# A change to a kernel

A Trainium2 kernel in raw Bass. Each change is traced through the code before it is run; then its result is given, and at the end why.

## The inputs

From the reference program:

~~~python
kernel_name = 'mk_flamingo_gated_d2_seqx_r4_4aa9a5'
~~~

The reference program's inputs, by name, type and shape:

~~~text
x: float32 [16, 256, 256]
ctx_768: float32 [16, 256, 192]
mask_BxS2_bk0: bool [16, 256]
g_xattn: float32 [2]
g_ffn: float32 [2]
L0_xattn_ln_x_g: float32 [192]
L0_xattn_ln_x_b: float32 [192]
L0_xattn_ln_l_g: float32 [256]
L0_xattn_ln_l_b: float32 [256]
L0_xattn_qn_g: float32 [64]
L0_xattn_kn_g: float32 [64]
L0_xattn_Wq: float32 [256, 256]
L0_xattn_Wkv: float32 [512, 192]
L0_xattn_Wlkv: float32 [512, 256]
L0_xattn_Wo: float32 [256, 256]
L0_xattn_bo: float32 [256]
L0_ffn_Wg: float32 [8, 256]
L0_ffn_W1: float32 [8, 352, 256]
L0_ffn_W2: float32 [8, 352, 256]
L0_ffn_W3: float32 [8, 256, 352]
L0_ffn_Ws1: float32 [352, 256]
L0_ffn_Ws2: float32 [352, 256]
L0_ffn_Ws3: float32 [256, 352]
L1_xattn_Wq: float32 [256, 256]
L1_xattn_bq: float32 [256]
L1_xattn_Wk: float32 [192, 256]
L1_xattn_bk: float32 [256]
L1_xattn_Wv: float32 [192, 256]
L1_xattn_bv: float32 [256]
L1_ffn_w_red: float32 [256, 16]
L1_ffn_wg: float32 [8, 16]
L1_ffn_W1: float32 [8, 256, 512]
L1_ffn_b1: float32 [8, 512]
L1_ffn_W2: float32 [8, 512, 256]
L1_ffn_b2: float32 [8, 256]
~~~

## The kernel

This version passes the check below. Parts that the changes do not touch are left out, as marked.

~~~python
import numpy as np
import concourse.bass as bass
from concourse import mybir
from contextlib import ExitStack
F32 = mybir.dt.float32
F16 = mybir.dt.float16
I32 = mybir.dt.int32
U8 = mybir.dt.uint8
ALU = mybir.AluOpType
ACT = mybir.ActivationFunctionType
AX = mybir.AxisListType
ds = bass.ds
P = 128
B, S, C = 16, 256, 256
DC = 192
H, D = 4, 64
T = S // P
KC = C // P
NT = B * T
NTOK = B * S
E = 8
# ... lines 22 to 36 left out
class Chain:
    def __init__(self, eng, sem, base=0):
        self.eng, self.sem, self.base, self.n = eng, sem, base, 0
    def link(self, ins):
        self.mark(ins)
        self.wait()
    def mark(self, ins):
        self.n += 1
        ins.then_inc(self.sem, 1)
    def wait(self):
        self.eng.wait_ge(self.sem, self.base + self.n)
# ... lines 48 to 54 left out
def program(nc, a, out):
    root = ExitStack()
    with root:
        def sb(name, shape, dt=F32, ctx=root):
            return ctx.enter_context(nc.sbuf_tensor(name, shape, dt))
        def sem(name, ctx=root):
            return ctx.enter_context(nc.semaphore(name))
# ... lines 62 to 67 left out
        g["XR"] = sb("residual", [P, NT, C])
# ... lines 69 to 71 left out
        g["headsel"] = sb("head_select", [P, 2])
# ... lines 73 to 84 left out
        g["carried"], g["carried_v"], g["carried_a"] = sem("carried_pool"), sem("carried_dve"), sem("carried_act")
# ... lines 86 to 108 left out
def phase_constants(nc, a, g):
    with ExitStack() as c:
        sem = lambda n: phase_semaphore(nc, g, n)
        filled, chosen, gates_in, gates_done = sem("c_filled"), sem("c_chosen"), sem("c_gates_in"), sem("c_gates_done")
        graw = c.enter_context(nc.sbuf_tensor("gates_raw", [P, 4], F32))
        with nc.Block() as block:
# ... lines 115 to 123 left out
            def _(v):
# ... lines 125 to 128 left out
                v.memset(g["headsel"][:], 0.0).then_inc(filled, 1)
                v.wait_ge(filled, 1)
                v.memset(g["headsel"][0:D, 0:1], 1.0)
                v.memset(g["padding"][:, NUMBER:NUMBER + 1], float(NTOK))
                v.memset(g["headsel"][D:P, 1:2], 1.0)
# ... lines 134 to 147 left out
class Weights:
    def __init__(self, nc, g, a, c, layer):
# ... lines 150 to 161 left out
        sem = lambda n: phase_semaphore(nc, g, f"w{layer}_{n}")
        self.landed = [sem(f"landed{p}") for p in range(2)]
# ... lines 164 to 173 left out
    def load(self, sp, j, q):
        sp.wait_ge(self.low_done, count(j - 1))
        inner = F0 if self.layer == 0 else F1
        sp.dma_start(self.stage1[q][:], self.first_rows[ds(j * P, P), :]).then_inc(self.landed[q], 16)
        for row, rows, _, place in self.second[q]:
            sp.dma_start(self.stage2[q][0:rows, place * C:(place + 1) * C],
                         self.second_rows[ds((j - q) * (inner // 2) + row, rows), :]).then_inc(self.landed[q], 16)
    def high(self, act, j, q):
        loads = 1 + len(self.second[q])
        act.wait_ge(self.landed[q], (j - q) * (8 * loads) + 16 * loads)
        act.sem_inc(self.g["carried_a"], 1)
# ... lines 185 to 192 left out
def count(value):
    return max(value, 0) if isinstance(value, int) else value
def within(i, n):
    return not isinstance(i, int) or 0 <= i < n
# ... lines 197 to 205 left out
class Route:
    def __init__(self, nc, g, c, tag, K, SL, PR, RUN, rows, wg):
        self.nc, self.g, self.K, self.SL, self.PR, self.RUN, self.rows, self.wg = nc, g, K, SL, PR, RUN, rows, wg
        sb = lambda n, s, d=F32: c.enter_context(nc.sbuf_tensor(f"{tag}_{n}", s, d))
        sem = lambda n: phase_semaphore(nc, g, f"{tag}_{n}")
        self.mv = sb("mean_var", [P, T, 2])
        self.st = sb("stats", [P, T, 6])
# ... lines 213 to 230 left out
        self.z_ready = sem("z_ready")
        self.z_turned = sem("z_turned")
        if K == 1:
            self.number = sb("token_numbers", [P, T])
# ... lines 235 to 240 stand in the diff
        self.prefix_ready = sem("prefix_ready")
        self.idx_ready = sem("idx_ready")
        self.scattered = [sem(f"scattered{p}") for p in range(2)]
        self.stored = [sem(f"stored{p}") for p in range(2)]
# ... lines 245 to 249 left out
    def pool_rstd(self, pool, n):
        ch = Chain(pool, self.pool_step, n * 2)
        pool.wait_ge(self.stats_ready, n + 1)
        ch.link(pool.tensor_tensor(self.rstd[:], self.mv[:, :, 1], self.g["epst"][:, 0:T], ALU.add))
        ch.mark(pool.tensor_tensor(self.rstd[:], self.rstd[:], self.g["mhalf"][:, 0:T], ALU.pow))
        ch.wait()
        pool.sem_inc(self.rstd_ready, 1)
    def vector_stats(self, v, n, x):
        ch = Chain(v, self.stat_step, n * T)
        v.sem_inc(self.g["carried_v"], 1)
        for t in range(T):
            ch.mark(v.bn_stats(self.st[:, t, :], x[:, t, :]))
        ch.wait()
        v.sem_inc(self.g["carried_v"], 1)
        for t in range(T):
            ins = v.bn_aggr(self.mv[:, t, :], self.st[:, t, :])
# ... lines 266 to 290 left out
    def pe_prefix(self, pe, n, bank):
        pe.wait_ge(self.assigned_ready, n + 1)
        g = self.g
        pe.matmul(bank[:, 0, :], g["triu"][:], self.A[:, 0, :], start=True, stop=True)
        pe.matmul(bank[:, 1, :], g["triu"][:], self.A[:, 1, :], start=True, stop=False)
        pe.matmul(bank[:, 1, :], g["ones"][:], self.A[:, 0, :], start=False, stop=True)
        pe.matmul(bank[:, 2, :], g["ones"][:], self.A[:, 0, :], start=True, stop=False)
        pe.matmul(bank[:, 2, :], g["ones"][:], self.A[:, 1, :], start=False, stop=True).then_inc(self.prefix_ready, 1)
    def act_exp(self, act, n):
        act.wait_ge(self.shifted_ready, n + 1)
        act.activation(self.ex[:], self.d[:], ACT.Exp).then_inc(self.exp_ready, 1)
    def vector_choose(self, v, n, p, logits, beside=None):
        ch = Chain(v, self.step, n * self.steps)
        bc = lambda x: x.unsqueeze(2).to_broadcast([P, T, E])
        def link(ins):
            ch.mark(ins)
            if beside:
                beside(ch.n - 1)
# ... lines 309 to 314 stand in the diff
            link(v.tensor_tensor(self.eq[:], src[:], bc(self.m[k][:]), ALU.is_equal))
            link(v.tensor_tensor(self.eq[:], self.eq[:], self.g["reviota"][:], ALU.mult))
            link(v.tensor_reduce(self.best[:], self.eq[:], AX.X, ALU.max))
            link(v.tensor_tensor(self.oh[k][:], self.eq[:], bc(self.best[:]), ALU.is_equal))
            if k == 0 and self.K == 2:
                link(v.scalar_tensor_tensor(self.work[:], self.oh[0][:], -BIG, self.L[:], ALU.mult, ALU.add))
                src = self.work
        if self.K == 2:
            ch.link(v.tensor_tensor(self.A[:], self.oh[0][:], self.oh[1][:], ALU.add))
        else:
            link(v.tensor_copy(self.A[:], self.oh[0][:]))
        v.sem_inc(self.assigned_ready, 1)
        ch.mark(v.tensor_tensor(self.d[:, :, 0:E], self.L[:], bc(self.m[0][:]), ALU.subtract))
        ch.mark(v.tensor_tensor(self.d[:, :, E], self.m[self.K - 1][:], self.m[0][:], ALU.subtract))
        ch.wait()
        v.sem_inc(self.shifted_ready, 1)
        assert ch.n == self.chosen_steps, ch.n
    def vector_slots(self, v, n, p, prefix):
        ch = Chain(v, self.step, n * self.steps)
        ch.n = self.chosen_steps
        v.wait_ge(self.exp_ready, n + 1)
        ch.link(v.tensor_reduce(self.sum[:], self.ex[:, :, 0:E], AX.X, ALU.add))
        ch.link(v.reciprocal(self.sum[:], self.sum[:]))
        if self.K == 1:
            ch.mark(v.tensor_scalar(self.z[p][:, :, SCALE], self.sum[:], self.g["gate"][:, 3:4], None, ALU.mult))
            ch.mark(v.tensor_copy(self.z[p][:, :, NUMBER], self.number[:]))
            ch.mark(v.tensor_scalar(self.number[:], self.number[:], float(S), None, ALU.add))
        else:
            ch.mark(v.tensor_copy(self.PR[:, ds(n * T, T), 0], self.sum[:]))
            ch.mark(v.tensor_tensor(self.PR[:, ds(n * T, T), 1], self.sum[:], self.ex[:, :, E], ALU.mult))
        v.wait_ge(self.prefix_ready, n + 1)
        ch.link(v.tensor_tensor(self.pos[:], prefix[:, 0:T, :], self.RUN[:].unsqueeze(1).to_broadcast([P, T, E]), ALU.add))
        ch.mark(v.tensor_tensor(self.RUN[:], self.RUN[:], prefix[:, T, :], ALU.add))
        for k in range(self.K):
            ch.link(v.tensor_tensor(self.eq[:], self.oh[k][:], self.pos[:], ALU.mult))
            ch.link(v.tensor_reduce(self.slf[:, :, k], self.eq[:], AX.X, ALU.add))
        if self.K == 2:
            ch.mark(v.tensor_copy(self.SL[:, ds(n * T, T), :], self.slf[:]))
        ch.link(v.tensor_copy(self.idx[p][:].rearrange("p k t -> p t k"), self.slf[:]))
        v.sem_inc(self.idx_ready, 1)
        assert ch.n == self.steps, ch.n
    def act_tokens(self, act, n, p):
        act.wait_ge(self.scattered[p], count((n - p) * (8 * T)))
        act.wait_ge(self.stats_ready, n + 1)
        act.sem_inc(self.g["carried_a"], 1)
        act.activation(self.z[p][:, :, TOKEN:TOKEN + C], self.g["XR"][:, ds(n * T, T), :], ACT.Copy).then_inc(self.tokens_copied, 1)
    def pool_scatter(self, pool, n, p):
        if self.K == 1:
            pool.wait_ge(self.tokens_copied, n + 1)
        pool.wait_ge(self.idx_ready, n + 1)
        pool.sem_inc(self.g["carried"], 1)
# ... lines 366 to 374 left out
class Table:
    def __init__(self, nc, g, c, layer, space):
# ... lines 377 to 380 left out
        sem = lambda n: phase_semaphore(nc, g, f"t{layer}_{n}")
# ... lines 382 to 389 left out
        self.after, self.part, self.more = take(self.routed, E1), take(self.routed, E1), take(E, NT)
        self.tiota, self.tf, self.jiota, self.jf = take(tiles, dt=I32), take(tiles), take(NT, dt=I32), take(NT)
        self.cnt, self.nt, self.before, self.base, self.steps = take(E), take(E), take(E1), take(E1), take(E1)
# ... lines 393 to 404 left out
    def vector_table(self, v):
        RUN, g, tiles, routed, E1, dummy = self.RUN, self.g, self.tiles, self.routed, self.E1, self.dummy
        tf, jf, cnt, more, nt, before, base, steps = self.tf, self.jf, self.cnt, self.more, self.nt, self.before, self.base, self.steps
        after, part, row, ex = self.after, self.part, self.row, self.ex
        ch = Chain(v, self.step)
        tt = v.tensor_tensor
        ch.link(v.tensor_copy(self.runi, RUN[:]))
        v.sem_inc(self.run_ready, 1)
# ... lines 413 to 419 left out
        ch.mark(v.tensor_copy(steps[:, 0:1], base[:, 0:1]))
        ch.mark(tt(steps[:, 1:E1], base[:, 1:E1], base[:, 0:E], ALU.subtract))
        full = [P, routed, E1]
        ch.link(tt(after[:], tf[:, 0:routed].unsqueeze(2).to_broadcast(full), before[:].unsqueeze(1).to_broadcast(full), ALU.is_ge))
        ch.mark(tt(part[:], after[:], steps[:].unsqueeze(1).to_broadcast(full), ALU.mult))
        ch.link(v.tensor_reduce(ex[:, 0:routed], after[:, :, 1:E], AX.X, ALU.add))
        ch.link(v.tensor_reduce(row[:, 0:routed], part[:], AX.X, ALU.add))
        ch.mark(v.scalar_tensor_tensor(row[:, 0:routed], tf[:, 0:routed], float(P), row[:, 0:routed], ALU.mult, ALU.add))
        if self.layer == 0:
            ch.mark(v.tensor_scalar(row[:, routed:tiles], tf[:, routed:tiles], float(P), float(SHARED - P * routed), ALU.mult, ALU.add))
            ch.mark(v.memset(ex[:, routed:tiles], float(E)))
            ch.mark(v.tensor_copy(g["base_steps"][:], steps[:, 0:E]))
        ch.wait()
        ch.mark(v.tensor_copy(g["tabrow"][:, 0:tiles], row[0:1, :]))
# ... lines 434 to 441 left out
def phase_attn0(nc, a, g):
    NS1 = DC - P
    with ExitStack() as c:
        sb = lambda n, s, d=F32: c.enter_context(nc.sbuf_tensor(f"a0_{n}", s, d))
        pb = lambda n: c.enter_context(nc.psum_tensor(f"a0_{n}", [P, 512], F32))
        sem = lambda n: phase_semaphore(nc, g, f"a0_{n}")
# ... lines 448 to 453 left out
        gains, gmax, gneg = sb("gain_rows", [P, 2, D]), sb("gain_bound", [P, 1]), sb("gain_products", [P, D])
        masku, maskf, bias = sb("mask_bytes", [P, B * T], U8), sb("mask_bias", [P, B, T]), sb("latent_bias", [P, 1])
        bo = sb("bo", [P, C])
        cin = [sb(f"ctx_in{p}", [P, T, DC]) for p in range(2)]
        st, mv, r1, r2 = sb("stats", [P, 4, 6]), sb("mean_var", [P, 4, 2]), sb("rstd", [P, 4]), sb("rstd2", [P, 2])
# ... lines 459 to 461 left out
        qs, sq = sb("q_tokens", [P, T * H, D]), sb("q_squares", [P, T * H, D])
        qn = sb("q_norm", [P, T, C])
        ksq = sb("k_squares", [P, 2, 512])
# ... lines 465 to 467 left out
        qTs = [halves(f"q_cols{p}", [P, 2, S]) for p in range(2)]
        kT = sb("k_cols", [P, 2, 2 * S])
        kTs = [halves(f"k_cols{p}", [P, 2, 2 * S]) for p in range(2)]
        va = [sb(f"v_ones{p}", [P, 4, H, D + 1]) for p in range(2)]
        pm = [sb(f"probs{i}", [P, 4, S]) for i in range(2)]
        rs = sb("o_rsum", [P, T, H])
# ... lines 474 to 480 left out
        TA, TB = pb("tail_cols"), pb("tail_rows")
        SC = [pb("scores0"), pb("scores1")]
        O = [pb("out0"), pb("out1")]
        rt = Route(nc, g, c, "r0", 2, g["SL0"], g["PR0"], g["RUN0"], g["z0"], wg)
        weights, table, dummies_padded = Weights(nc, g, a, c, 0), Table(nc, g, c, 0, [x[:].rearrange("p j s -> p (j s)") for x in (pm[0], pm[1], ksq)]), sem("dummies_padded")
        consts_in, consts_ready, const_step = sem("consts_in"), sem("consts_ready"), sem("const_step")
        landed = [sem(f"landed{p}") for p in range(2)]
        s1_stats, s1_rstd, s1_norm, s1_turned, s1_cols = (sem(f"s1_{x}") for x in ("stats", "rstd", "norm", "turned", "cols"))
        v_done, proj_ready, freed_act, freed_dve = sem("v_done"), sem("proj_ready"), sem("proj_freed_act"), sem("proj_freed_dve")
        s1_ksq, s1_ssq, s1_ssk, s1_ss, s1_rq, s1_rr = (sem(f"s1_{x}") for x in ("ksq", "ssq", "ssk", "ss", "rq", "rr"))
        KSUM = TB[:, S:S + 16]
# ... lines 492 to 497 left out
        d0, d1, d2, p1 = sem("dve_step0"), sem("dve_step1"), sem("dve_step2"), sem("pool_step1")
        D0, D1, D2, P1 = 4, 4, 4, 7
        loads = [(cols[:], a["cols0"]), (wq[:], a["wq0"].rearrange("(k p) f -> p k f", p=P)), (wo[:], a["wo0"].rearrange("(k p) f -> p k f", p=P)),
# ... lines 501 to 504 left out
                 (gains[:].rearrange("p k d -> p (k d)"), a["gains"].rearrange("(o n) -> o n", o=1).to_broadcast([P, 2 * D])),
                 (masku[:], a["mask"])]
        n_consts = 16 * len(loads)
        with nc.Block() as block:
            @block.sync
            def _(sp):
                def load(m, p):
                    sp.wait_ge(landed[p], count((m - p) * 16))
                    sp.dma_start(g["XR"][:, ds(m * T, T), :], a["x"][ds(m * S, S), :].rearrange("(t p) c -> p t c", p=P)).then_inc(landed[p], 16)
                    sp.wait_ge(s1_norm, count(m - 1))
                    sp.dma_start(cin[p][:], a["ctx"][ds(m * S, S), :].rearrange("(t p) c -> p t c", p=P)).then_inc(landed[p], 16)
                def store(m, p):
                    sp.wait_ge(rt.z_ready, m + 1)
                    sp.dma_start(g["z0"][ds(m * S + SHARED, S), :].rearrange("(t p) c -> p t c", p=P), rt.z[p][:]).then_inc(rt.stored[p], 16)
# ... lines 519 to 533 left out
                rt.finish(sp, True)
                sp.wait_ge(dummies_padded, 16 * E)
            @block.gpsimd
            def _(pool):
                def rstd(m):
                    ch = Chain(pool, p1, m * P1)
# ... lines 540 to 547 left out
                    pool.sem_inc(s1_rstd, 1)
                    assert ch.n == P1, ch.n
                def squares(m, p):
                    pool.wait_ge(s1_ssk, count(m))
                    for i in range(2):
                        pool.wait_ge(freed_act, 3 * m + 2 + i)
                        ins = pool.tensor_tensor(ksq[:, i, :], kT[:, i, :], kT[:, i, :], ALU.mult)
                    ins.then_inc(s1_ksq, 1)
# ... lines 556 to 563 left out
                def step(n, q):
# ... lines 565 to 568 left out
                    if within(n - 1, B):
                        rt.pool_rstd(pool, n - 1)
# ... lines 571 to 576 left out
                    if within(n - 2, B):
                        rt.pool_scatter(pool, n - 2, q)
                over_batches(pool, -2, step)
            @block.scalar
            def _(act):
# ... lines 582 to 584 left out
                def front_lat_cols(m):
                    act.wait_ge(v_done, count(m))
# ... lines 587 to 607 left out
                def front_k(m, p, i):
                    if i == 0:
                        act.wait_ge(s1_ksq, count(m))
# ... lines 611 to 613 left out
                    act.activation(kTs[p][0][:, i, :], RB[1 - i][:], ACT.Copy, scale=1.0 / WSCALE).then_inc(freed_act, 1)
                def front_q(m, p):
                    act.wait_ge(s1_qturned, m + 1)
                    act.activation(qTs[p][0][:].rearrange("p k s -> p (k s)"), RB[1][:], ACT.Copy, scale=gqk[:, 0:1]).then_inc(s1_qT, 1)
                def exps_of(m, p, i):
                    pair, jt = divmod(i, 4)
# ... lines 620 to 623 left out
                    act.sem_inc(g["carried_a"], 1)
                    for x in range(2):
                        h = 2 * pair + x
                        b = maskf[:, ds(m, 1), jt] if jt < 2 else bias[:, 0:1]
                        act.activation(pm[x][:, jt, :], SC[x][:, 0:S], ACT.Exp, bias=b,
                                       scale=rr[p][:, jt * 4 + h:jt * 4 + h + 1]).then_inc(exps, 1)
# ... lines 630 to 632 left out
                    act.activation(onTs[0][:].rearrange("p k s -> p (k s)"), TA[:], ACT.Copy).then_inc(s2_cols, 1)
                def step(n, q):
                    core, front, tail = within(n, B), within(n + 1, B), within(n - 1, B)
                    if core:
# ... lines 637 to 644 stand in the diff
                        tail_cols(n - 1)
                    if front:
                        front_ctx_cols(n + 1)
                    if core:
                        exps_of(n, q, 2)
                    if front:
                        front_ctx_high(n + 1)
# ... lines 652 to 657 stand in the diff
                        front_k(n + 1, 1 - q, 0)
                    if core:
                        exps_of(n, q, 4)
                    if front:
                        front_k(n + 1, 1 - q, 1)
                    if core:
                        exps_of(n, q, 5)
                        exps_of(n, q, 6)
                    if tail:
                        rt.act_cols(act, n - 1, TA[:].rearrange("p (k s) -> p k s", k=KC))
                    if core:
# ... lines 669 to 671 left out
                    if front:
# ... lines 673 to 678 left out
            def _(v):
# ... lines 680 to 683 left out
                def constants():
                    v.wait_ge(consts_in, n_consts)
                    ch = Chain(v, const_step)
                    ch.link(v.tensor_scalar(gate64[:], g["gate"][:, 0:1], 1.0 / WSCALE, None, ALU.mult))
                    ch.link(v.scalar_tensor_tensor(gqk[:], gqk[:], D ** -0.5, knraw[:], ALU.mult, ALU.mult))
                    ch.link(v.tensor_tensor(gneg[:], gains[:, 0, :], gains[:, 1, :], ALU.mult))
                    ch.link(v.tensor_reduce(gmax[:], gneg[:], AX.X, ALU.max, apply_absolute_value=True))
                    ch.link(v.tensor_scalar(bias[:], gmax[:], -(D ** 0.5), None, ALU.mult))
                    ch.link(v.tensor_copy(maskf[:].rearrange("p b t -> p (b t)"), masku[:]))
                    ch.link(v.tensor_scalar(maskf[:], maskf[:], BIG, -BIG, ALU.mult, ALU.add))
                    ch.link(v.tensor_scalar(maskf[:], maskf[:], bias[:, 0:1], None, ALU.add))
                    ch.link(v.tensor_scalar(bo[:], bo[:], g["gate"][:, 0:1], None, ALU.mult))
                    for p in range(2):
                        ch.mark(v.memset(va[p][:, :, :, D:D + 1], 1.0))
# ... lines 698 to 711 stand in the diff
                    ins.then_inc(s1_stats, 1)
                def pre_norm(m, p):
                    v.wait_ge(s1_turned, count(2 * m))
                    v.wait_ge(s1_rstd, m + 1)
                    x = XRTile(g["XR"], m)
                    for t in range(T):
                        v.tensor_scalar(xn[:, t, :], x[:, t, :], mv[:, t, 0:1], r1[:, t:t + 1], ALU.subtract, ALU.mult)
                        ins = v.tensor_scalar(cn[:, t, :], cin[p][:, t, :], mv[:, 2 + t, 0:1], r1[:, 2 + t:3 + t], ALU.subtract, ALU.mult)
                    ins.then_inc(s1_norm, 1)
                def front_lat_low(m):
                    v.wait_ge(s1_high, 2 * m + 1)
                    v.tensor_tensor(lTs[1][:], lT[:], lTs[0][:], ALU.subtract).then_inc(s1_low, 1)
                def front_ctx_low(m):
                    v.wait_ge(s1_high, 2 * m + 2)
                    for k, (o, w) in enumerate(CTX_CHUNKS):
                        ins = v.tensor_tensor(cTs[1][0:w, k, :], cT[0:w, k, :], cTs[0][0:w, k, :], ALU.subtract)
                    ins.then_inc(s1_low, 1)
                def front_k_low(m, p, i):
                    v.wait_ge(freed_act, 3 * m + 2 + i)
                    v.tensor_tensor(kTs[p][1][:, i, :], kT[:, i, :], kTs[p][0][:, i, :], ALU.subtract).then_inc(k_low, 1)
                def front_q_low(m, p):
                    v.wait_ge(s1_qT, m + 1)
                    v.scalar_tensor_tensor(qTs[p][1][:].rearrange("p k s -> p (k s)"), RB[1][:], gqk[:, 0:1],
                                           qTs[p][0][:].rearrange("p k s -> p (k s)"), ALU.mult, ALU.subtract).then_inc(q_low, 1)
                def tail_o_low(m):
                    v.wait_ge(s2_cols, m + 1)
                    v.tensor_tensor(onTs[1][:].rearrange("p k s -> p (k s)"), TA[:], onTs[0][:].rearrange("p k s -> p (k s)"), ALU.subtract).then_inc(o_low, 1)
                def front_squares(m, p):
                    ch = chains["front1"] = Chain(v, d1, m * D1)
# ... lines 741 to 744 left out
                    ch.mark(v.tensor_scalar(ss[:, 0:8], ss[:, 0:8], 1.0 / D, 1e-16, ALU.mult, ALU.max))
                    ch.wait()
                    v.sem_inc(s1_ssq, 1)
                def front_v(m, p, i):
                    v.tensor_scalar(va[p][:, 2 * i:2 * i + 2, :, 0:D].rearrange("p j h d -> p (j h) d"),
                                    RB[1 - i][:].rearrange("p (x d) -> p x d", d=D), 1.0 / WSCALE, None, ALU.mult).then_inc(freed_dve, 1)
                def front_sums(m):
                    ch = chains["front1"]
                    v.wait_ge(s1_rr, count(m))
                    ch.link(v.tensor_scalar(ss[:, 8:24], KSUM, 1.0 / D, 1e-16, ALU.mult, ALU.max))
                    v.sem_inc(s1_ss, 1)
                    assert ch.n == D1, ch.n
                def front_qn(m):
                    v.wait_ge(s1_qturned, count(m))
# ... lines 759 to 771 stand in the diff
                                              rs[:, t, :].unsqueeze(2).to_broadcast([P, H, D]), ALU.mult)
                    ins.then_inc(s2_on, 1)
                def tail_x1(m):
                    ch = chains["tail"]
                    xr = g["XR"][:, ds(m * T, T), :]
                    v.wait_ge(s2_wo, m + 1)
                    ch.link(v.scalar_tensor_tensor(xo[:], TB[:].rearrange("p (t c) -> p t c", t=T), gate64[:, 0:1], xr, ALU.mult, ALU.add))
                    ch.link(v.tensor_tensor(xr, xo[:], bo[:].unsqueeze(1).to_broadcast([P, T, C]), ALU.add))
                    assert ch.n == D2, ch.n
                    rt.vector_stats(v, m, XRTile(g["XR"], m))
                def step(n, q):
                    front, tail = within(n + 1, B), within(n - 1, B)
# ... lines 784 to 803 stand in the diff
                        front_squares(n + 1, 1 - q)
                    if tail:
                        tail_x1(m)
                    if front:
# ... lines 808 to 810 left out
                    if tail:
                        rt.vector_z(v, m, 1 - q, XRTile(g["XR"], m), True)
                    if front:
                        front_k_low(n + 1, 1 - q, 1)
                        front_qn(n + 1)
                        v.wait_ge(pv, count(8 * n))
# ... lines 817 to 830 stand in the diff
            @block.tensor
            def _(pe):
                pe.wait_ge(consts_in, n_consts)
# ... lines 834 to 869 left out
                def project_v_ctx(m):
                    pe.wait_ge(freed_act, 3 * m + 2)
                    for t in range(T):
                        for k, (o, r) in enumerate(CTX_CHUNKS):
                            for x, w in PASSES:
# ... lines 875 to 894 stand in the diff
                    for i in range(2):
                        for t in range(T):
                            ins = pe.transpose(RB[1][:, i * S + t * P:i * S + (t + 1) * P], qn[:, t, i * P:(i + 1) * P], ident[:])
                    ins.then_inc(s1_qturned, 1)
                def score(m, p, i):
                    pair, jt = divmod(i, 4)
                    pe.wait_ge(exps, count(16 * m + 2 * i))
                    if i == 0:
                        pe.wait_ge(q_low, m + 1)
                        pe.wait_ge(k_low, 2 * m + 2)
                    for x, w in PASSES:
                        for half in range(2):
                            lo = half * D
                            ins = pe.matmul(SC[half][:, 0:S], kTs[p][w][lo:lo + D, pair, jt * P:(jt + 1) * P],
                                            qTs[p][x][lo:lo + D, pair, :], start=x + w == 0, stop=x == 1)
                    ins.then_inc(scores, 1)
                def products(m, p, i):
                    pair, jt = divmod(i, 4)
                    if i == 0:
                        pe.wait_ge(freed_dve, 2 * m + 2)
                        pe.wait_ge(s2_on, count(m))
                    pe.wait_ge(exps, 16 * m + 2 * i + 2)
                    for x in range(2):
                        h = 2 * pair + x
                        for t in range(T):
                            ins = pe.matmul(O[t][:, h * (D + 1):(h + 1) * (D + 1)], pm[x][:, jt, t * P:(t + 1) * P], va[p][:, jt, h, :],
                                            start=i + x == 0, stop=i + x == 8)
                    ins.then_inc(pv, 1)
                def turn_o(m):
                    pe.wait_ge(rt.cols_ready, count(m))
                    pe.wait_ge(s2_on, m + 1)
                    for k in range(KC):
                        for t in range(T):
# ... lines 928 to 934 stand in the diff
                            for x, w in PASSES:
                                ins = pe.matmul(TB[:, t * C:(t + 1) * C], onTs[x][:, k, t * P:(t + 1) * P], wos[w][:, k, :],
                                                start=k + x + w == 0, stop=k == KC - 1 and x == 1)
                    ins.then_inc(s2_wo, 1)
                def step(n, q):
                    core, front, tail = within(n, B), within(n + 1, B), within(n - 1, B)
                    m, f = n - 1, n + 1
                    if isinstance(n, int) and n == 0:
                        pe.wait_ge(consts_ready, 2)
                    if core:
# ... lines 945 to 957 stand in the diff
                        project_q(f)
                    if core:
                        score(n, q, 2)
                        products(n, q, 1)
                    if tail:
                        project_o(m)
                    if core:
                        score(n, q, 3)
                        products(n, q, 2)
                    if front:
                        project_k(f, 0)
                    if core:
                        score(n, q, 4)
                        products(n, q, 3)
                    if front:
                        project_k(f, 1)
                    if core:
                        score(n, q, 5)
                        products(n, q, 4)
                    if front:
                        project_v_ctx(f)
                    if core:
                        score(n, q, 6)
                    if tail:
                        rt.pe_turn(pe, m, 1 - q, TA[:].rearrange("p (k s) -> p k s", k=KC))
# ... lines 983 to 1000 stand in the diff
                over_batches(pe, -2, step)
class XRTile:
    def __init__(self, xr, n):
        self.xr, self.n = xr, n
    def __getitem__(self, k):
        _, t, _ = k
        return self.xr[:, ds(self.n * T + t, 1), :].rearrange("p o c -> p (o c)")
# ... lines 1008 to 1010 left out
class TileExperts:
# ... lines 1012 to 1030 left out
    def ahead(self):
        if self.looping:
            self.eng.reg_load(self.register[(self.q + 1) % 4], self.at(self.s + 1))
        elif within(self.s + 1, self.n):
# ... lines 1035 to 1052 left out
def phase_experts(nc, a, g, layer, out=None):
# ... lines 1054 to 1064 left out
    with ExitStack() as c:
        sb = lambda n, s, d=F32: c.enter_context(nc.sbuf_tensor(f"e{layer}_{n}", s, d))
        pb = lambda n: c.enter_context(nc.psum_tensor(f"e{layer}_{n}", [P, 512], F32))
        sem = lambda n: phase_semaphore(nc, g, f"e{layer}_{n}")
        NZ = 4
        NY = 2 if layer == 0 else 4
# ... lines 1071 to 1084 left out
        landed, stored = [sem(f"landed{p}") for p in range(NZ)], [sem(f"stored{p}") for p in range(NY)]
# ... lines 1086 to 1092 left out
        with nc.Block() as block:
            @block.sync
            def _(sp):
                def step(s, q):
                    i, p = s + 3, (q + 3) % NZ
                    if within(i, tiles):
                        r = sp.value_load(g["tabrow"][0:1, ds(i, 1)], min_val=0, max_val=rows - P)
                        sp.wait_ge(turned, count(i - NZ + 1))
                        sp.dma_start(zs[p][:], zd[ds(r, P), 0:C]).then_inc(landed[p], 16)
# ... lines 1102 to 1114 left out
            def _(pool):
                def step(s, q):
                    i, p = s - 2, (q - 2) % NY
                    if within(i, tiles):
                        pool.wait_ge(y_out, i + 1)
                        pool.sem_inc(g["carried"], 1)
# ... lines 1121 to 1125 left out
            def _(pe):
                pe.wait_ge(blank, NH)
                experts = experts_on(pe)
                def step(s, q):
# ... lines 1130 to 1143 left out
                    if within(i, tiles):
                        z = (q + 1) % NZ
                        pe.wait_ge(landed[z], (i - z) * (16 // NZ) + 16)
# ... lines 1147 to 1198 left out
            def _(v):
                def slots_to_results():
                    ch = Chain(v, slot_step)
# ... lines 1202 to 1253 left out
def phase_attn1(nc, a, g):
    with ExitStack() as c:
        sb = lambda n, s, d=F32: c.enter_context(nc.sbuf_tensor(f"a1_{n}", s, d))
        pb = lambda n: c.enter_context(nc.psum_tensor(f"a1_{n}", [P, 512], F32))
        sem = lambda n: phase_semaphore(nc, g, f"a1_{n}")
# ... lines 1259 to 1269 left out
        cin = [sb(f"ctx_in{p}", [P, T, DC]) for p in range(2)]
        st, mv, r1 = sb("stats", [P, T, 6]), sb("mean_var", [P, T, 2]), sb("rstd", [P, T])
# ... lines 1272 to 1280 left out
        SC, PT, O, R = pb("scores"), pb("prob_turn"), pb("out"), pb("route")
        rt = Route(nc, g, c, "r1", 1, None, None, g["RUN1"], g["z1"], wg)
# ... lines 1283 to 1300 left out
        with nc.Block() as block:
            @block.sync
            def _(sp):
# ... lines 1304 to 1306 left out
                def load_ctx(m, p):
                    sp.wait_ge(s1_turned, count(m - 1))
                    sp.dma_start(cin[p][:], a["ctx"][ds(m * S, S), :].rearrange("(t p) c -> p t c", p=P)).then_inc(landed_c[p], 16)
# ... lines 1310 to 1327 left out
                rt.finish(sp, False)
# ... lines 1329 to 1331 left out
            def _(pool):
                pool.iota(numbers[:], pattern=[[P, T]], base=0, channel_multiplier=1).then_inc(numbered, 1)
                def fetch(n, p):
                    pool.wait_ge(slots_ready, n + 1)
                    pool.sem_inc(g["carried"], 1)
# ... lines 1337 to 1339 left out
                def rstd(m):
                    ch = Chain(pool, p1, m * P1)
# ... lines 1342 to 1344 left out
                    pool.sem_inc(s1_rstd, 1)
                    assert ch.n == P1
                def step(n, q):
                    if within(n - 1, B):
                        rt.pool_rstd(pool, n - 1)
# ... lines 1350 to 1358 left out
                    if within(n - 2, B):
                        rt.pool_scatter(pool, n - 2, q)
                over_batches(pool, -4, step, B - 5)
            @block.scalar
            def _(act):
# ... lines 1364 to 1382 left out
                def exps(n):
                    act.wait_ge(p_turned, count(n))
                    act.wait_ge(maxed, n + 1)
                    for t in range(T):
                        ins = act.activation(pm[:, t, :], SC[:, t * S:(t + 1) * S], ACT.Exp, bias=nmax[:, t:t + 1], accum_out=esum[:, t:t + 1])
# ... lines 1388 to 1392 left out
                def step(n, q):
                    core, front, tail = within(n, B), within(n + 1, B), within(n - 1, B)
# ... lines 1395 to 1397 left out
                    if front:
                        columns(n + 1)
                    if core:
                        exps(n)
                    if front:
                        bias_q_or_k(n + 1, 1 - q, 0)
                    if core:
                        prob_columns(n)
                    if within(n - 2, B):
                        rt.act_exp(act, n - 2)
                    if tail:
                        rt.act_cols(act, n - 1, PT[:].rearrange("p (k s) -> p k s", k=KC))
                        rt.act_tokens(act, n - 1, 1 - q)
                    if front:
# ... lines 1412 to 1418 left out
            def _(v):
                v.memset(cT[ONES:ONES + 1, 1, :], 1.0).then_inc(ones_ready, 1)
                chains = {}
                def router_norms():
                    v.wait_ge(numbered, 1)
                    v.tensor_copy(rt.number[:], numbers[:])
                    v.wait_ge(consts_in, n_consts)
                    ch = Chain(v, cstep)
# ... lines 1427 to 1429 left out
                    v.sem_inc(wg_norms, 1)
                    return ch
                def router_joint(ch):
                    v.wait_ge(wg_norms, 2)
                    ch.link(v.tensor_scalar(wg1[:], wg1[:], wnorm[:, 0:1], None, ALU.mult))
                    v.sem_inc(consts_ready, 1)
                    v.wait_ge(wg_turned, 1)
                    ch.link(v.tensor_copy(wgn[:], R[0:16, 0:E]))
                    v.sem_inc(consts_ready, 1)
                    v.wait_ge(wg_turned, 2)
                    ch.link(v.tensor_copy(wg[:].rearrange("p k e -> p (k e)"), R[:, 16:16 + KC * E]))
                    v.sem_inc(consts_ready, 1)
# ... lines 1442 to 1445 left out
                def x2_step(m, p, i):
                    xr = g["XR"][:, ds(m * T, T), :]
                    if i == 0:
                        chains["x2"] = Chain(v, d1, m * D1)
                        v.wait_ge(landed_y[p], (m - p) * 8 + 16)
                        v.wait_ge(gathered[p], (m - p) * 32 + 64)
                    ch, (k, t) = chains["x2"], divmod(i, T)
                    if i in (2, 4, 5):
                        ch.wait()
                    if i < 4:
                        ch.mark(v.scalar_tensor_tensor(ysh[p][:, t, :], yk[p][:, k, t, :], pr[p][:, t, k:k + 1], ysh[p][:, t, :], ALU.mult, ALU.add))
                    elif i == 4:
                        ch.mark(v.scalar_tensor_tensor(xr, ysh[p][:], g["gate"][:, 2:3], xr, ALU.mult, ALU.add))
                    else:
                        if i == 5:
                            v.sem_inc(s1_x2, 1)
                        ch.mark(v.bn_stats(st[:, i - 5, :], XRTile(g["XR"], m)[:, i - 5, :]))
                def x2_mean_var():
                    ch = chains["x2"]
                    ch.wait()
                    v.sem_inc(g["carried_v"], 1)
                    for t in range(T):
                        ins = v.bn_aggr(mv[:, t, :], st[:, t, :])
                    ins.then_inc(s1_stats, 1)
                    assert ch.n == D1, ch.n
                def pre_norm(m):
                    v.wait_ge(s1_turned, count(m))
                    v.wait_ge(s1_rstd, m + 1)
                    x = XRTile(g["XR"], m)
# ... lines 1475 to 1477 left out
                def maxima(n):
                    v.wait_ge(expd, count(n))
                    v.wait_ge(scored, n + 1)
                    v.tensor_reduce(nmax[:], SC[:].rearrange("p (t s) -> p t s", t=T), AX.X, ALU.max, negate=True).then_inc(maxed, 1)
                def scales(n):
                    ch = Chain(v, d2, n * D2)
# ... lines 1484 to 1486 left out
                def x3(m):
                    ch = Chain(v, d2, m * D2)
                    ch.n = 2
                    v.wait_ge(pv, m + 1)
                    xr = XRTile(g["XR"], m)
                    for t in range(T):
                        ch.mark(v.scalar_tensor_tensor(xr[:, t, :], O[:, t * C:(t + 1) * C], rs[:, t:t + 1], xr[:, t, :], ALU.mult, ALU.add))
                    ch.wait()
                    assert ch.n == D2, ch.n
                    rt.vector_stats(v, m, xr)
                def step(n, q):
                    core, front, tail = within(n, B), within(n + 1, B), within(n - 1, B)
# ... lines 1499 to 1532 left out
            def _(pe):
# ... lines 1534 to 1572 left out
                def score(n, p):
                    pe.wait_ge(freed_act, 2 * n + 2)
                    pe.wait_ge(expd, count(n))
                    for t in range(T):
                        for k in range(KC):
                            ins = pe.matmul(SC[:, t * S:(t + 1) * S], qT[p][:, k, t * P:(t + 1) * P], kT[p][:, k, :], start=k == 0, stop=k == KC - 1)
                    ins.then_inc(scored, 1)
                def turn_probs(n):
                    pe.wait_ge(rt.cols_ready, count(n - 1))
# ... lines 1582 to 1586 left out
                def products(n, p):
                    pe.wait_ge(v_tokens, n + 1)
                    pe.wait_ge(p_cols, n + 1)
                    for t in range(T):
                        for j in range(T):
                            ins = pe.matmul(O[:, t * C:(t + 1) * C], pT[:, j, t * P:(t + 1) * P], vt[p][:, j, :], start=j == 0, stop=j == T - 1)
                    ins.then_inc(pv, 1)
                def step(n, q):
                    core, front, tail = within(n, B), within(n + 1, B), within(n - 1, B)
# ... lines 1596 to 1602 left out
                    if within(n - 2, B):
                        pe.wait_ge(rt.idx_ready, count(n - 2))
# ... lines 1605 to 1654 left out
~~~

## The check

Each version is built for the chip and then run in the instruction-level simulator with its race detector on. The run must end, and the outputs must be finite and agree with the reference within bounds. A version can fail by a data race, a semaphore race, a deadlock, NaN or inf, wrong values, a read of memory that it has not written, or a refusal by the build. The simulator fills memory that was never written with NaN and refuses most reads of bytes that still belong to an earlier tile.

## Change 1, to the kernel above

~~~diff
--- before.py
+++ after.py
@@ -235,6 +235,7 @@
             self.tokens_copied = sem("tokens_copied")
         self.cols_ready = sem("cols_ready")
         self.logits_ready = sem("logits_ready")
+        self.logits_copied = sem("logits_copied")
         self.shifted_ready = sem("shifted_ready")
         self.exp_ready = sem("exp_ready")
         self.assigned_ready = sem("assigned_ready")
@@ -309,6 +310,7 @@
             ch.wait()
         v.wait_ge(self.logits_ready, n + 1)
         link(v.tensor_copy(self.L[:], logits))
+        v.sem_inc(self.logits_copied, 1)
         src = self.L
         for k in range(self.K):
             link(v.tensor_reduce(self.m[k][:], src[:], AX.X, ALU.max))
@@ -637,8 +639,6 @@
                         exps_of(n, q, 0)
                     if front:
                         front_lat_high(n + 1)
-                    if within(n - 2, B):
-                        rt.act_exp(act, n - 2)
                     if core:
                         exps_of(n, q, 1)
                     if tail:
@@ -652,6 +652,8 @@
                         front_q_tokens(n + 1)
                     if core:
                         exps_of(n, q, 3)
+                    if within(n - 2, B):
+                        rt.act_exp(act, n - 2)
                     if within(n + 1, weights.parts):
                         weights.high(act, n + 1, 1 - q)
                     if front:
@@ -698,14 +700,18 @@
                     ch.wait()
                     v.sem_inc(consts_ready, 3)
                 chains = {}
-                def pre_stats(m, p):
-                    ch = chains["front"] = Chain(v, d0, m * D0)
-                    v.wait_ge(landed[p], (m - p) * 16 + 32)
-                    x = XRTile(g["XR"], m)
-                    for t in range(T):
-                        ch.mark(v.bn_stats(st[:, 2 + t, :], cin[p][:, t, :]))
-                        ch.mark(v.bn_stats(st[:, t, :], x[:, t, :]))
-                    ch.wait()
+                def pre_stats(m, p, i):
+                    if i == 0:
+                        chains["front"] = Chain(v, d0, m * D0)
+                        v.wait_ge(landed[p], (m - p) * 16 + 32)
+                        v.sem_inc(g["carried_v"], 1)
+                    ch = chains["front"]
+                    if i < 2:
+                        ch.mark(v.bn_stats(st[:, 2 + i, :], cin[p][:, i, :]))
+                    else:
+                        ch.mark(v.bn_stats(st[:, i - 2, :], XRTile(g["XR"], m)[:, i - 2, :]))
+                def pre_mean_var(m):
+                    chains["front"].wait()
                     v.sem_inc(g["carried_v"], 1)
                     for t in range(4):
                         ins = v.bn_aggr(mv[:, t, :], st[:, t, :])
@@ -759,13 +765,14 @@
                     v.wait_ge(s1_rq, m + 1)
                     v.tensor_tensor(qn[:].rearrange("p t (h d) -> p (t h) d", d=D), qs[:], rq[:].unsqueeze(2).to_broadcast([P, 8, D]),
                                     ALU.mult).then_inc(s1_qn, 1)
-                def tail_on(m):
+                ov = [O[t][:, 0:H * (D + 1)].rearrange("p (h e) -> p h e", h=H) for t in range(T)]
+                def tail_rsum(m):
                     ch = chains["tail"] = Chain(v, d2, m * D2)
                     v.wait_ge(pv, 8 * m + 8)
-                    ov = [O[t][:, 0:H * (D + 1)].rearrange("p (h e) -> p h e", h=H) for t in range(T)]
                     for t in range(T):
                         ch.mark(v.reciprocal(rs[:, t, :], ov[t][:, :, D]))
-                    ch.wait()
+                def tail_on(m):
+                    chains["tail"].wait()
                     v.wait_ge(s2_turned, count(m))
                     for t in range(T):
                         ins = v.tensor_tensor(on[:, t, :].rearrange("p (h d) -> p h d", h=H), ov[t][:, :, 0:D],
@@ -784,20 +791,28 @@
                     m = n - 1
                     if isinstance(n, int) and n == -1:
                         split_weights()
-                    if tail:
-                        tail_on(m)
-                    if front:
-                        front_lat_low(n + 1)
+                    def beside(i):
+                        if tail and i == 0:
+                            tail_rsum(m)
+                        elif tail and i == 1:
+                            tail_on(m)
+                        elif front and i == 2:
+                            front_lat_low(n + 1)
+                        elif within(n + 2, B) and 3 <= i < 7:
+                            pre_stats(n + 2, q, i - 3)
+                        elif within(n + 2, B) and i == 7:
+                            pre_mean_var(n + 2)
+                        elif tail and i == 8:
+                            tail_o_low(m)
+                        elif front and i == 9:
+                            front_ctx_low(n + 1)
+                    if within(n - 2, B):
+                        rt.vector_choose(v, n - 2, q, TB[:, 0:T * E].rearrange("p (t e) -> p t e", t=T), beside)
+                    else:
+                        for i in range(10):
+                            beside(i)
                     if isinstance(n, int) and n == B + 1:
                         table.vector_numbers(v)
-                    if within(n - 2, B):
-                        rt.vector_slots(v, n - 2, q, TB[:, 128:128 + (T + 1) * E].rearrange("p (t e) -> p t e", t=T + 1))
-                    if tail:
-                        tail_o_low(m)
-                    if front:
-                        front_ctx_low(n + 1)
-                    if within(n + 2, B):
-                        pre_stats(n + 2, q)
                     if isinstance(n, int) and n == -1:
                         constants()
                     if front:
@@ -817,14 +832,16 @@
                         v.wait_ge(proj_ready, 4 * n + 8)
                         front_v(n + 1, 1 - q, 0)
                         v.wait_ge(s1_ssk, n + 2)
+                        v.wait_ge(rt.prefix_ready, count(n - 1))
                         front_sums(n + 1)
+                    if within(n - 2, B):
+                        rt.vector_slots(v, n - 2, q, TB[:, 128:128 + (T + 1) * E].rearrange("p (t e) -> p t e", t=T + 1))
+                    if front:
+                        v.wait_ge(v_done, n + 2)
+                        front_v(n + 1, 1 - q, 1)
                     if within(n + 1, weights.parts):
                         weights.low(v, n + 1, 1 - q)
-                    if tail:
-                        rt.vector_choose(v, m, 1 - q, TB[:, 0:T * E].rearrange("p (t e) -> p t e", t=T))
-                    if front:
-                        v.wait_ge(v_done, n + 2)
-                        front_v(n + 1, 1 - q, 1)
+                    if front:
                         front_q_low(n + 1, 1 - q)
                 over_batches(v, -2, step)
                 table.vector_table(v)
@@ -875,20 +892,21 @@
                                 ins = pe.matmul(RB[1][:, t * C:(t + 1) * C], cTs[x][0:r, k, t * P:(t + 1) * P], wcs[w][0:r, k, C:2 * C],
                                                 start=k + x + w == 0, stop=k == 1 and x == 1)
                     ins.then_inc(proj_ready, 1)
-                def key_sums(m):
-                    pe.wait_ge(s1_ksq, m + 1)
-                    for jt in range(4):
-                        for i in range(2):
-                            ins = pe.matmul(KSUM[:, jt * 4 + i * 2:jt * 4 + i * 2 + 2], ksq[:, i, jt * P:(jt + 1) * P], g["headsel"][:], start=True, stop=True)
-                    ins.then_inc(s1_ssk, 1)
-                def project_v_lat(m):
+                def project_v_lat_key_sums(m):
                     pe.wait_ge(freed_act, 3 * m + 3)
                     for t in range(T):
                         for k in range(KC):
                             for x, w in PASSES:
                                 ins = pe.matmul(RB[0][:, t * C:(t + 1) * C], lTs[x][:, k, t * P:(t + 1) * P], wls[w][:, k, C:2 * C],
                                                 start=k + x + w == 0, stop=k == KC - 1 and x == 1)
-                    ins.then_inc(v_done, 1)
+                            if t + k == 2:
+                                ins.then_inc(v_done, 1)
+                            if t == 0 and k == 0:
+                                pe.wait_ge(s1_ksq, m + 1)
+                            jt = t * KC + k
+                            for i in range(2):
+                                ins = pe.matmul(KSUM[:, jt * 4 + i * 2:jt * 4 + i * 2 + 2], ksq[:, i, jt * P:(jt + 1) * P], g["headsel"][:], start=True, stop=True)
+                    ins.then_inc(s1_ssk, 1)
                 def turn_q(m):
                     pe.wait_ge(freed_dve, 2 * m + 1)
                     pe.wait_ge(s1_qn, m + 1)
@@ -928,7 +946,7 @@
                             ins = pe.transpose(TA[:, k * S + t * P:k * S + (t + 1) * P], on[:, t, k * P:(k + 1) * P], ident[:])
                     ins.then_inc(s2_turned, 1)
                 def project_o(m):
-                    pe.wait_ge(rt.idx_ready, count(m))
+                    pe.wait_ge(rt.logits_copied, count(m))
                     pe.wait_ge(o_low, m + 1)
                     for t in range(T):
                         for k in range(KC):
@@ -945,13 +963,11 @@
                         score(n, q, 0)
                     if front:
                         turn_ctx(f)
-                    if within(n - 2, B):
-                        rt.pe_prefix(pe, n - 2, TB[:, 128:128 + (T + 1) * E].rearrange("p (t e) -> p t e", t=T + 1))
+                    if core:
+                        score(n, q, 1)
+                        products(n, q, 0)
                     if tail:
                         turn_o(m)
-                    if core:
-                        score(n, q, 1)
-                        products(n, q, 0)
                     if isinstance(n, int) and n == -1:
                         pe.wait_ge(w_low, len(split))
                     if front:
@@ -983,18 +999,21 @@
                     if core:
                         products(n, q, 5)
                     if front:
-                        key_sums(f)
+                        project_v_lat_key_sums(f)
+                    if within(n - 2, B):
+                        rt.pe_prefix(pe, n - 2, TB[:, 128:128 + (T + 1) * E].rearrange("p (t e) -> p t e", t=T + 1))
                     if core:
                         score(n, q, 7)
                     if front:
-                        project_v_lat(f)
+                        turn_q(f)
+                    if core:
+                        products(n, q, 6)
+                    if front:
                         pe.wait_ge(s1_ss, f + 1)
                     if tail:
+                        pe.wait_ge(rt.idx_ready, count(m))
                         rt.pe_logits(pe, m, TB[:, 0:T * E].rearrange("p (t e) -> p t e", t=T))
-                    if front:
-                        turn_q(f)
-                    if core:
-                        products(n, q, 6)
+                    if core:
                         products(n, q, 7)
                     if within(n + 2, B):
                         turn_lat(n + 2)
~~~

### Trace

1. Hunks in order. (a) New semaphore `logits_copied` in `Route`. (b) `vector_choose` increments it after copying TB logits into `L`. (c, d) `act_exp(n-2)` moves from after `exps_of(n,q,0)` to after `exps_of(n,q,3)`. (e) `pre_stats` splits into four calls plus `pre_mean_var`, with one more `carried_v` increment. (f) `tail_on` splits into `tail_rsum` and `tail_on`. (g) The VectorE step runs `vector_choose(n-2)` first, with other work in `beside(i)`. (h) `vector_slots` moves after `front_sums`, which gains a `prefix_ready` wait; `weights.low` moves. (i) `key_sums` merges into `project_v_lat`. (j) `project_o` waits on `logits_copied` instead of `idx_ready`. (k, l) `pe_prefix` moves late, `turn_o` follows `products(n,q,0)`, `turn_q` precedes `pe_logits`, and `pe_logits` gains an `idx_ready` wait.

2. Does `beside` get every index from 0 to 9? `link` does `ch.mark(ins)`, then `beside(ch.n - 1)`, then `ch.wait()`. With K=2 the calls are 1 copy, 6 for k=0 (max, equal, mult, best, one-hot, work) and 5 for k=1. That is 12 calls, i = 0..11, so all ten branches run. Where `n-2` is outside 0..15 (n = -2..1), `for i in range(10): beside(i)` runs them. At n = 17, `tail`, `front` and `within(n+2)` are all false, so nothing is owed.

3. Do the split chains keep their counts? `pre_stats` marks once for each i in 0..3: rows 2 and 3 from `cin`, rows 0 and 1 from XR, four in all, equal to `D0 = 4`. `pre_mean_var` starts with `chains["front"].wait()`. `tail_rsum` marks 2, `tail_on` waits for them before reading `rs`, and `tail_x1` links 2 more: D2 = 4. `ov` holds only access patterns. The landed wait is at i = 0, ahead of all four reads. Counts agree.

4. TB is one bank holding logits 0:16, prefix 128:152, KSUM 256:272 and the whole of `project_o`. The Trainium skill's PSUM page says two engines on one bank and quadrant collide even at different columns, so each neighbouring pair needs an order. TensorE's order in step n is `project_o(n-1)`, `pe_turn(n-1)`, key sums of n+1, `pe_prefix(n-2)`, `pe_logits(n-1)`. VectorE's reads of TB are logits(n-2), `tail_x1(n-1)`, `front_sums(n+1)`, `vector_slots(n-2)`.

5. Can `project_o(n-1)` overwrite logits(n-2) before the copy? It waits `logits_copied >= n-1`. The increment for n-2 is number n-1 and follows `link`, whose `ch.wait()` covers the copy. At n=2 that is value 1 from choose(0); at n=1 `count(0)` is 0 and no logits exist yet; at n=16 it is 15, from choose(14). Reads of KSUM and prefix in step n-1 ended before that step's `pe_logits` or `s1_ss` wait passed. Closed by the new semaphore.

6. Key sums against `tail_x1(n-1)`: `rt.pe_turn(pe, m, ...)` stands before them and transposes the z that `vector_z` makes after x1. Its wait line is left out; key sums already stood after that same call, and `pe_prefix` now follows it as well. At n=17 there is no tail, and x1(15) preceded choose(15), whose `assigned_ready` the prefix awaits.

7. Could VectorE read KSUM while TensorE writes the prefix? `front_sums` is preceded by `s1_ssk >= n+2` and `prefix_ready >= n-1`; prefix(n-2) brings the latter to n-1. Both writers are then done. The next TB writer, `pe_logits`, waits `s1_ss >= n+2` when front holds, and `idx_ready >= n-1`, incremented after the last slots link. At n=2 those are 4 and 1; at n=15 and 16 front is false and `idx_ready` alone covers the slots reads. No overlap remains.

8. Does the merged function signal correctly? With T=KC=2, `t + k == 2` holds only at t=1, k=1, on the last V matmul of RB[0]. `jt = t*KC + k` runs 0,1,2,3, so all 16 KSUM columns are written; the first two writes come after `s1_ksq`. `s1_ssk` sits on the last. The start flags of KSUM act on TB, while the open sum is in RB[0]; the skill's PSUM page limits the clear to the output's bank. No partial sum is lost.

9. Deadlock in a middle step, n=5. VectorE: choose(3) needs logits of step 4. i=0 waits `pv >= 40`, `products(4,7)` of step 4. i=1 needs `turn_o(3)` of step 4. i=2 needs ScalarE's `front_lat_high(6)`, after `exps_of(5,·,0)`. TensorE: score 0, turn_ctx, score 1, then `products(5,0)` wanting `s2_on >= 5`, given by i=1; then `turn_o(4)`. ScalarE's `tail_cols(4)` gives i=8. `project_q` and score 2 free `exps_of 2` and `front_ctx_high(6)`, which gives i=9. `project_o(4)` needs i=8 only. Score 3 frees `exps_of 3`, and only then does ScalarE wait on `shifted_ready`, which choose can reach. At its old place `act_exp` would have preceded work that choose awaits; the move breaks that cycle.

10. Late part of n=5. TensorE's key sums, then prefix wanting `assigned_ready` 4, already given. `turn_q(6)` wants `front_v(6,0)` and `s1_qn`, both ahead of `front_sums`. `front_v` wants `proj_ready >= 28`, four per batch for seven batches. `front_sums` and slots then run; slots wants `exp_ready` 4 from ScalarE, already past. `pe_logits` gets `idx_ready` 4, and the later `front_v(6,1)` has `v_done`. No cycle in the printed lines.

11. Single buffers `A`, `d`, `ex`, `oh`, `eq`: choose(n-2) and slots(n-2) are now in one step with no other choose between, and slots awaits both ScalarE's exp and TensorE's prefix. The `step` chain stays contiguous: choose ends at `chosen_steps`, slots resumes there. `RUN` is final before `vector_table`. `idx[q]` reuse still follows `vector_z(n-2)`, whose lines are left out. The lifetimes of `A`, `d`, `ex`, `oh`, `eq` no longer cross a step.

12. `lTs` reuse: ScalarE's `front_lat_cols` waits `v_done`, still on the last V matmul, and the skill's TensorE page says matmuls complete in order. `ksq` reuse waits `s1_ssk` on the last key sum. RB[1] is overwritten by `turn_q` only after `freed_dve >= 2f+1`. The O banks: `products(n,0)` waits `s2_on`, after both split reads. `logits_copied` takes one more semaphore in each routing phase; the allocation lines are left out.

13. No fault follows from the printed lines. The riskiest new access is `front_sums` reading KSUM in TB while the moved `pe_prefix` could write that bank; `v.wait_ge(rt.prefix_ready, count(n - 1))` closes it, and the `s1_ss` and `idx_ready` waits close the far side. The forecast is that the version passes, with residual doubt over hidden waits.

Verdict before the run: it passes the check (chance of passing: 80 in 100).

### Result

The version passed the check.

## Why change 1 passed

A near version failed with a data race:

~~~text
PsumBankConflict: PSUM bank conflict (core 0): DVE READ(a0_tail_rows) and the earlier PE WRITE(a0_tail_rows) both use PSUM bank 3, partitions 0-31, and nothing orders them: the earlier instruction is PE instruction #579 and engine DVE is only synchronized with PE instructions through #574.
Prior Instruction I-3970 :  PE Matmult out=[dt.float32@a0_tail_rows_set+144:[[512, 128], [1, 8]]] in=[dt.float16@r0_assigned_set+8:[[16, 128], [1, 8]], dt.float16@ones_set:[[128, 128], [1, 128]]] start_tensor_calc=False stop_tensor_calc=True tile_size=(128, 128) tile_position=(0, 0)  update:S[r0_prefix_ready]++1
[cut]
~~~

From that version to this one (the hunks that bear on the fault; 5 others are left out):

~~~diff
--- before.py
+++ after.py
@@ -833,12 +833,14 @@
                         front_v(n + 1, 1 - q, 0)
                         v.wait_ge(s1_ssk, n + 2)
+                        v.wait_ge(rt.prefix_ready, count(n - 1))
                         front_sums(n + 1)
                     if within(n - 2, B):
                         rt.vector_slots(v, n - 2, q, TB[:, 128:128 + (T + 1) * E].rearrange("p (t e) -> p t e", t=T + 1))
+                    if front:
+                        v.wait_ge(v_done, n + 2)
+                        front_v(n + 1, 1 - q, 1)
                     if within(n + 1, weights.parts):
                         weights.low(v, n + 1, 1 - q)
                     if front:
-                        v.wait_ge(v_done, n + 2)
-                        front_v(n + 1, 1 - q, 1)
                         front_q_low(n + 1, 1 - q)
                 over_batches(v, -2, step)
~~~

The place most easily broken is TB, one PSUM bank that holds the key sums, the prefix and the logits. The change puts `pe_prefix(n-2)` directly after the key sums of n+1, while VectorE is about to read KSUM. `v.wait_ge(s1_ssk, n + 2)` covers only the key sums. `v.wait_ge(rt.prefix_ready, count(n - 1))` keeps it right, since prefix(n-2) is the increment that brings that semaphore to n-1.

The near version lacks that line. Its message names a PE write at `a0_tail_rows_set+144` from the ones and `r0_assigned` operands, updating `r0_prefix_ready`: the last matmul of `pe_prefix` (128 + 16 = 144). VectorE was synchronized through #574 and the write is #579. `pe_prefix` has five matmuls, so #574 is likely the last key sum. The cut message does not name the read; it is likely `front_sums`, because `vector_slots` waits for `prefix_ready` itself.

The rule is from the Trainium skill's PSUM page: two engines on one bank and quadrant collide even at disjoint columns. The message applies it to bank 3, partitions 0-31. Before change 1, `pe_prefix` stood early in the step, and VectorE ran `vector_slots(n-2)`, with its own wait, before `front_sums`.

The trace in hindsight. Step 7 decided it: it asked about KSUM against the prefix and quoted the wait that the near version lacks.

One step is false in its words. Step 9 says "`project_o(4)` needs i=8 only"; the code also has `pe.wait_ge(rt.logits_copied, count(m))`, here 4. That increment comes from choose(3), ahead of i=8 on the same engine, so the deadlock argument stands.

Steps 6, 11 and 12 rested partly on left-out lines: the wait in `pe_turn`, the lines of `vector_z`, and the semaphore allocation. The pass settles these doubts for the simulator only; a chip run is not run.

To carry over. When a change moves a matmul group next to another group in the same PSUM bank, check that each reader of the earlier group's columns either waits for the later group too, as `front_sums` does for the prefix, or is waited for by it, as `pe_logits` does through `s1_ss` and `idx_ready`, because a wait on the earlier group's semaphore alone leaves the later writes unordered.
